# Parallel slot attention and gated feed-forward layer with 4-bit feed-forward weights

A Trainium2 kernel in Tile, and a series of changes to it. Each change is traced through the code, then its result is given.

The kernel normalises 2,048 tokens in four groups of 512 and adds to them an attention branch (32 steps, one per group and head pair) and a gated feed-forward branch whose weights are decoded on chip from 4-bit codes. Each iteration of the main loop collects events, most with a place from `POS`, sorts them by place and then by the order in which they were put, and calls `tick()` after each one. Matmuls are written at once in the event, while most of the vector, scalar and GpSimd work that follows sits in generators in `chains`, and each `tick()` advances every generator by one segment in the order of insertion. `need` ticks until given generators have finished, and `new` calls it for the generators registered on the tile whose slot is about to be taken. PSUM is one tag, `ps`, with eight slots; data dependencies between engines are synchronised by the tile framework from the order in which the code writes the instructions.

## The inputs

The reference program's inputs, by name, type and shape:

~~~text
L0_attn_hidden_states: float32 [8, 256, 256]
L0_attn_Wq: float32 [2048, 256]
L0_attn_Wk: float32 [2048, 256]
L0_attn_Wv: float32 [2048, 256]
L0_attn_Wg: float32 [2048, 256]
L0_attn_Wo: float32 [256, 2048]
L0_attn_Ws1: float32 [16, 256]
L0_attn_Ws2: float32 [1024, 16]
L0_attn_bs2: float32 [1024]
L0_attn_g_norm_weight: float32 [128]
L0_ffn_gate_W_packed: int32 [2048, 128]
L0_ffn_gate_scales: float32 [2048, 8]
L0_ffn_up_W_packed: int32 [2048, 128]
L0_ffn_up_scales: float32 [2048, 8]
L0_ffn_down_W_packed: int32 [256, 1024]
L0_ffn_down_scales: float32 [256, 64]
~~~

## The kernel

This version passes the check below.

~~~python
from contextlib import ExitStack
import numpy as np
import concourse.bass as bass
import concourse.tile as tile
from concourse import mybir
from concourse._compat import with_exitstack
from concourse.masks import make_identity, make_upper_triangular
F32 = mybir.dt.float32
I32 = mybir.dt.int32
AF = mybir.ActivationFunctionType
ALU = mybir.AluOpType
AX = mybir.AxisListType
PSUM = bass.MemoryType.PSUM
P = 128
B, T, D = 8, 256, 256
H, DK, M = 16, 128, 64
MLP = 2048
NTOK = B * T
G = 512
NG = NTOK // G
TC = G // P
EPS = 1e-5
CLAMP = 32.0
SCALE = DK ** -0.5
GELU_C = 0.7978845608028654
GELU_A = 0.044715
POS = {
    "scores": (0.0, 0.04),
    "turn": 0.07,
    "softmax": 0.15,
    "weights": (0.19, 0.22),
    "low": 0.2,
    "states": 0.3,
    "outputs": (0.3, 0.36),
    "back": (0.6, 0.66),
    "close": (0.1, 0.25),
    "rope": (0.36, 0.45, 0.54, 0.63),
    "sums": 0.55,
    "vg": (0.12, 0.3, 0.72, 0.85),
}
NORMS = {1: 1, 3: 2, 5: 3}
LAST = [1.8, 2.0]
DUE = [3, 6, 6, 7, 8, 9, 10, 11, 12, 12, 13, 14, 15, 16, 17, 18, 18, 19, 20, 21, 22, 23, 24]
@with_exitstack
def layer_kernel(ctx: ExitStack, tc: tile.TileContext, a: dict, out: bass.AP):
    nc = tc.nc
    const = ctx.enter_context(tc.tile_pool(name="const", bufs=1))
    ps_p = ctx.enter_context(tc.tile_pool(name="ps", bufs=8, space=PSUM))
    ln = ctx.enter_context(tc.tile_pool(name="ln", bufs=1))
    ff = ctx.enter_context(tc.tile_pool(name="ff", bufs=2))
    de = ctx.enter_context(tc.tile_pool(name="de", bufs=1))
    aw = ctx.enter_context(tc.tile_pool(name="aw", bufs=1))
    p1 = ctx.enter_context(tc.tile_pool(name="p1", bufs=1))
    p2 = ctx.enter_context(tc.tile_pool(name="p2", bufs=2))
    chains = []
    held = {}
    def need(*gens):
        while any(c in chains for c in gens):
            tick()
    def tick():
        for c in list(chains):
            if next(c, chains) is chains:
                chains.remove(c)
    def new(pool, shape, tag, bufs=1, dtype=F32):
        users = held.setdefault(tag, [])
        if len(users) >= bufs:
            need(*users[-bufs])
        t = pool.tile(shape, dtype, tag=tag, name=tag, bufs=bufs)
        users.append([])
        at_tag[id(t)] = t, users[-1]
        return t
    at_tag = {}
    def chain(gen, *tiles):
        chains.append(gen)
        for t in tiles:
            at_tag[id(t)][1].append(gen)
        return gen
    def bank():
        return new(ps_p, [P, 512], "ps", 8)
    res = const.tile([P, NTOK // P, D], F32, tag="res", name="res")
    xT = const.tile([P, 2, NTOK], F32, tag="xT", name="xT")
    ident = const.tile([P, P], F32, tag="ident", name="ident")
    mask = const.tile([P, 3 * P], F32, tag="mask", name="mask")
    tri, ones = mask[:, 0:P], mask[:, P : 2 * P]
    nhalf = const.tile([P, TC], F32, tag="nhalf", name="nhalf")
    bm2 = const.tile([P, 1], F32, tag="bm2", name="bm2")
    bm6 = const.tile([P, 1], F32, tag="bm6", name="bm6")
    cos = const.tile([P, T], F32, tag="cos", name="cos")
    sin = const.tile([P, T], F32, tag="sin", name="sin")
    w_s1 = const.tile([P, 2, 64], F32, tag="w_s1", name="w_s1")
    w_s2 = const.tile([64, H * M], F32, tag="w_s2", name="w_s2")
    one_at = const.tile([64, 1], F32, tag="one_at", name="one_at")
    gw = const.tile([P, 1], F32, tag="gw", name="gw")
    w_o = const.tile([P, H, D], F32, tag="w_o", name="w_o")
    w_gate = const.tile([P, 2, MLP], F32, tag="w_gate", name="w_gate")
    w_up = const.tile([P, 2, MLP], F32, tag="w_up", name="w_up")
    w_down = const.tile([P, 2, MLP], F32, tag="w_down", name="w_down")
    w_dn = w_down.rearrange("p n (c d) -> p (n c) d", d=D)
    steps = [(g, hp) for g in range(NG) for hp in range(H // 2)]
    N = len(steps)
    wts = {}
    def load_x(g):
        nc.sync.dma_start(
            out=res[:, g * TC : (g + 1) * TC, :],
            in_=a["x"][g * G : (g + 1) * G, :].rearrange("(i p) d -> p i d", p=P),
        )
    def load_w(n, k):
        if n < N:
            w = aw.tile([P, 2, 2, 2 * DK], F32, tag=f"wts{k}", name=f"wts{k}")
            nc.sync.dma_start(out=w, in_=a["wqkvg"][steps[n][1]][:, k : k + 2])
            wts[n, k] = w
    load_x(0)
    nc.sync.dma_start(out=w_s1.rearrange("p c f -> p (c f)"), in_=a["ws1"])
    nc.sync.dma_start(out=one_at, in_=a["one_at"])
    for r in (0, 32):
        nc.sync.dma_start(out=w_s2[r : r + 16, :], in_=a["ws2"])
        nc.sync.dma_start(out=w_s2[r + 16 : r + 17, :], in_=a["bs2"])
    load_w(0, 0)
    nc.sync.dma_start(out=cos, in_=a["cos"])
    nc.sync.dma_start(out=sin, in_=a["sin"])
    load_w(0, 2)
    make_identity(nc, ident)
    nc.gpsimd.memset(ones, 1.0)
    make_upper_triangular(nc, mask[:, 0:P])
    make_upper_triangular(nc, mask[:, 2 * P : 3 * P])
    nc.gpsimd.memset(nhalf, -0.5)
    nc.gpsimd.memset(bm2, -2.0)
    nc.gpsimd.memset(bm6, -6.0)
    ctx.enter_context(tc.manual_schedule())
    normed = {}
    def norm(g):
        st = ln.tile([P, TC, 6], F32, tag="st", name="st")
        mv = ln.tile([P, TC, 2], F32, tag="mv", name="mv")
        rstd = ln.tile([P, TC], F32, tag="rstd", name="rstd")
        for i in range(TC):
            nc.vector.bn_stats(st[:, i, :], res[:, g * TC + i, :])
            nc.vector.bn_aggr(mv[:, i, :], st[:, i, :])
        nc.vector.tensor_scalar(rstd, mv[:, :, 1], EPS, None, ALU.add)
        nc.gpsimd.tensor_tensor(rstd, rstd, nhalf, ALU.pow)
        yield
        for h in (0, 2):
            xn = ln.tile([P, 2, D], F32, tag="xn", name="xn")
            for i in range(2):
                nc.vector.tensor_scalar(
                    xn[:, i, :], res[:, g * TC + h + i, :], mv[:, h + i, 0:1],
                    rstd[:, h + i : h + i + 1], ALU.subtract, ALU.mult,
                )
            yield
            ps = bank()
            for c in range(2):
                for i in range(2):
                    nc.tensor.transpose(
                        ps[:, (2 * c + i) * P : (2 * c + i + 1) * P], xn[:, i, c::2], ident
                    )
            t = g * G + h * P
            nc.scalar.copy(xT[:, :, t : t + 2 * P], ps.rearrange("p (c t) -> p c t", c=2))
            yield
    LD, CH = 512, 256
    packed = {}
    parts = []
    def load_packed(m):
        if m < 12:
            pk = new(de, [P, LD], "pk", 2, I32)
            sc = new(de, [P, LD], "sc", 2)
            nc.sync.dma_start(out=pk, in_=a["codes"][m])
            nc.sync.dma_start(out=sc, in_=a["scales"][m])
            packed[m] = pk, sc
    def decode_next():
        m, o = len(parts) // 2, len(parts) % 2 * CH
        if o == 0:
            load_packed(m + 1)
        q, w = m // 3, (w_gate, w_up, w_down)[m % 3]
        pks, scs = packed[m]
        pk, sc = pks[:, o : o + CH], scs[:, o : o + CH]
        f = q * LD + o if m % 3 == 2 else o // CH * (MLP // 2) + q * CH
        w = w[:, :, f : f + CH]
        u, sg = (new(de, [P, 2, CH], k, 1, I32) for k in ("u", "sg"))
        ra, rb = (new(de, [P, 2, CH], k, 1) for k in ("ra", "rb"))
        def work():
            nc.vector.tensor_scalar(u[:, 0, :], pk, 7, None, ALU.bitwise_and)
            nc.vector.tensor_scalar(u[:, 1, :], pk, 4, 7, ALU.logical_shift_right, ALU.bitwise_and)
            yield
            nc.scalar.activation(ra, u, AF.Relu, bias=bm2, scale=0.5)
            nc.scalar.activation(rb, u, AF.Relu, bias=bm6)
            yield
            nc.vector.tensor_scalar(sg[:, 0, :], pk, 8, 28, ALU.bitwise_and, ALU.logical_shift_left)
            nc.vector.tensor_scalar(sg[:, 1, :], pk, 128, 24, ALU.bitwise_and, ALU.logical_shift_left)
            nc.gpsimd.tensor_tensor(ra, ra, rb, ALU.add)
            yield
            nc.vector.scalar_tensor_tensor(rb, u, 0.5, ra, ALU.mult, ALU.add)
            yield
            nc.gpsimd.tensor_tensor(rb, rb, sc.unsqueeze(1).to_broadcast([P, 2, CH]), ALU.mult)
            yield
            yield
            nc.vector.tensor_tensor(w.bitcast(I32), rb.bitcast(I32), sg, ALU.bitwise_xor)
        parts.append(chain(work(), pks, scs, u, sg, ra, rb))
    inter = {}
    done = {}
    left = 4 + H // 2 // 2
    def added(t):
        done[t] = done.get(t, 0) + 1
        if done[t] == left:
            nc.sync.dma_start(
                out=out[t * P : (t + 2) * P, :].rearrange("(i p) d -> p i d", p=P),
                in_=res[:, t : t + 2, :],
            )
    def add_to(t, ps):
        r = res[:, t : t + 2, :]
        nc.vector.tensor_tensor(r, ps, r, ALU.add)
        added(t)
        yield
    def blocks(q):
        return (2 * q, 2 * q + 1, 2 * q + 8, 2 * q + 9)
    def ffn_block(g, n):
        gs = slice(g * G, (g + 1) * G)
        ns = slice(n * P, (n + 1) * P)
        if g == 0 and n < 8 and n % 2 == 0:
            while len(parts) < 6 * (n // 2 + 1):
                decode_next()
                tick()
            need(*parts)
        pg = pgt = bank()
        for c in range(2):
            nc.tensor.matmul(
                pg, lhsT=w_gate[:, c, ns], rhs=xT[:, c, gs], start=c == 0, stop=c == 1
            )
        t = new(ff, [P, G], "t", 2)
        def gated():
            nc.scalar.activation(t, pg, AF.Square)
            yield
            nc.gpsimd.tensor_scalar(t, t, GELU_A, 1.0, ALU.mult, ALU.add)
            yield
            nc.vector.tensor_tensor(t, pg, t, ALU.mult)
            yield
            nc.scalar.activation(t, t, AF.Tanh, scale=GELU_C)
            yield
            nc.vector.scalar_tensor_tensor(t, t, 1.0, pg, ALU.add, ALU.mult)
        first = chain(gated(), pgt, t)
        yield
        pu = bank()
        for c in range(2):
            nc.tensor.matmul(
                pu, lhsT=w_up[:, c, ns], rhs=xT[:, c, gs], start=c == 0, stop=c == 1
            )
        it = new(ff, [P, G], "inter", 5)
        def both():
            while first in chains:
                yield
            nc.vector.scalar_tensor_tensor(it, t, 0.5, pu, ALU.mult, ALU.mult)
            yield
        inter[g, n] = it, chain(both(), t, it, pu)
    def ffn_down(g, q, i):
        need(*(inter[g, n][1] for n in blocks(q)))
        pst = bank()
        ps = pst.rearrange("p (i d) -> p i d", i=2)
        for k in range(2):
            for n in blocks(q):
                nc.tensor.matmul(
                    ps[:, k, :], lhsT=inter[g, n][0][:, (i + k) * P : (i + k + 1) * P],
                    rhs=w_dn[:, n, :], start=n == 2 * q, stop=n == 2 * q + 9,
                )
        chain(add_to(g * TC + i, ps), pst)
    def ffn():
        for q in range(4):
            for g in range(NG):
                for _ in normed.pop(g, ()):
                    pass
                for n in blocks(q):
                    yield from ffn_block(g, n)
                    yield
                for i in (0, 2):
                    ffn_down(g, q, i)
                    yield
    cos_b = cos.unsqueeze(1).to_broadcast([P, 2, T])
    sin_b = sin.unsqueeze(1).to_broadcast([P, 2, T])
    of = {n: {} for n in range(N)}
    rTs = {}
    def load_wo():
        nc.sync.dma_start(out=gw, in_=a["gw"])
        for h in range(0, H, 4):
            nc.sync.dma_start(out=w_o[:, h : h + 4, :], in_=a["wo"][:, h : h + 4, :])
    def scale_wo(h):
        nc.gpsimd.tensor_scalar(
            w_o[:, h : h + 4, :], w_o[:, h : h + 4, :], gw, 0.5, ALU.mult, ALU.mult
        )
    def low_rank(g):
        rT = p1.tile([64, G], F32, tag="rT", name="rT")
        ps = bank()
        for c in range(2):
            nc.tensor.matmul(
                ps[0:64, :], lhsT=w_s1[:, c, :], rhs=xT[:, c, g * G : (g + 1) * G],
                start=c == 0, stop=c == 1,
            )
        nc.scalar.activation(rT, ps[0:64, :], AF.Identity, bias=one_at)
        rTs[g] = rT
    def states(n):
        g, hp = steps[n]
        ms = slice(hp * P, (hp + 1) * P)
        rT, to = rTs[g], of[n]
        es = to["es"] = new(p1, [P, TC, P], "es")
        esT = to["esT"] = new(p2, [P, G], "esT", 2)
        ps, psT = bank(), bank()
        for i in range(TC):
            ts = slice(i * P, (i + 1) * P)
            nc.tensor.matmul(ps[:, ts], lhsT=rT[0:17, ts], rhs=w_s2[0:17, ms], start=True, stop=True)
            nc.tensor.matmul(
                psT[:, ts], lhsT=w_s2[32:49, ms], rhs=rT[32:49, ts], start=True, stop=True
            )
        def work():
            both = ((es.rearrange("p i m -> p (i m)"), ps), (esT, psT))
            for t, q in both:
                nc.vector.tensor_scalar(t, q, CLAMP, -CLAMP, ALU.min, ALU.max)
            yield
            for t, q in both:
                nc.scalar.activation(t, t, AF.Exp)
        to["states"] = chain(work(), ps, psT, es, esT)
    def sums(n):
        to = of[n]
        need(to["states"])
        es = to["es"]
        enz = to["enz"] = new(p1, [P, TC, P], "enz")
        pst = bank()
        ps = pst.rearrange("p (i m) -> p i m", m=P)
        nc.tensor.matmul(ps[:, 0::2, :], lhsT=tri, rhs=es[:, 0::2, :], start=True, stop=True)
        nc.tensor.matmul(ps[:, 1::2, :], lhsT=ones, rhs=es[:, 0::2, :], start=True, stop=False)
        nc.tensor.matmul(ps[:, 1::2, :], lhsT=tri, rhs=es[:, 1::2, :], start=False, stop=True)
        def work():
            for i in range(TC):
                nc.vector.reciprocal(enz[:, i, :], ps[:, i, :])
                yield
        to["sums"] = chain(work(), pst, enz)
    def rope(n, j, which):
        g, hp = steps[n]
        w = wts[n, 0][:, which, :, j * DK : (j + 1) * DK]
        ps = bank()
        for c in range(2):
            nc.tensor.matmul(
                ps, lhsT=w[:, c, :], rhs=xT[:, c, g * G : (g + 1) * G], start=c == 0, stop=c == 1
            )
        tag = "qk"[which]
        y = new(p2, [P, 2, T], tag, 2)
        z = new(p2, [P, 2, T], "z", 2)
        pv = ps.rearrange("p (b t) -> p b t", b=2)
        def work():
            nc.scalar.copy(z[0:64], pv[64:128])
            nc.scalar.copy(z[64:128], pv[0:64])
            nc.vector.tensor_tensor(y, pv, cos_b, ALU.mult)
            yield
            nc.gpsimd.tensor_tensor(z, z, sin_b, ALU.mult)
            nc.gpsimd.tensor_tensor(y, y, z, ALU.add)
        of[n][tag, j] = y, chain(work(), ps, y, z)
    def value(n, i):
        to = of[n]
        if i == 0:
            to["v"] = new(p2, [P, TC, 2 * DK], "v", 2)
        v, (pst, ps) = to["v"], vg(n, 0, i)
        def work():
            nc.scalar.copy(v[:, i : i + 2, :], ps)
            yield
        to["v", i] = chain(work(), pst, v)
    def gate(n, i):
        to = of[n]
        if i == 0:
            to["sg"] = new(p2, [P, TC, 2 * DK], "sgate", 2)
        s, (pst, ps) = to["sg"][:, i : i + 2, :], vg(n, 1, i)
        def work():
            nc.scalar.activation(s, ps, AF.Tanh, scale=0.5)
            yield
            nc.vector.scalar_tensor_tensor(s, s, 1.0, ps, ALU.add, ALU.mult)
        to["sg", i] = chain(work(), pst, to["sg"])
    def vg(n, which, i):
        g, w = steps[n][0], wts[n, 2]
        pst = bank()
        ps = pst.rearrange("p (i d) -> p i d", i=2)
        for k in range(2):
            tt = slice(g * G + (i + k) * P, g * G + (i + k + 1) * P)
            for c in range(2):
                nc.tensor.matmul(
                    ps[:, k, :], lhsT=xT[:, c, tt], rhs=w[:, which, c, :],
                    start=c == 0, stop=c == 1,
                )
        return pst, ps
    def masked(ts, pss):
        for t, ps in zip(ts, pss):
            nc.vector.tensor_tensor(t, ps[:, 0 : 3 * P], mask, ALU.mult)
        yield
    def scores(n, j):
        (q, qc), (k, kc) = of[n]["q", j], of[n]["k", j]
        need(qc, kc)
        pss, ats = [], []
        for b in range(2):
            ps = bank()
            nc.tensor.matmul(
                ps[:, 0:T], lhsT=k[:, b, 0:P], rhs=q[:, b, :], start=True, stop=True
            )
            nc.tensor.matmul(
                ps[:, T : T + P], lhsT=k[:, b, P:T], rhs=q[:, b, P:T], start=True, stop=True
            )
            pss.append(ps)
            ats.append(new(p2, [P, 3 * P], "at", 5))
        of[n]["at", j] = ats, chain(masked(ats, pss), *ats, *pss)
    def softmax(n):
        to = of[n]
        need(to["at", 0][1], to["at", 1][1], to["sums"])
        es, enz = to["es"], to["enz"]
        okt = bank()
        ok = okt.rearrange("p (i m) -> p i m", m=P)
        for j in range(2):
            for b in range(2):
                at, mj = to["at", j][0][b], slice(j * M, (j + 1) * M)
                nc.tensor.matmul(
                    ok[:, 2 * b, mj], lhsT=at[:, 0:P], rhs=es[:, 2 * b, mj],
                    start=True, stop=True,
                )
                nc.tensor.matmul(
                    ok[:, 2 * b + 1, mj], lhsT=at[:, P : 2 * P], rhs=es[:, 2 * b, mj],
                    start=True, stop=False,
                )
                nc.tensor.matmul(
                    ok[:, 2 * b + 1, mj], lhsT=at[:, 2 * P : 3 * P], rhs=es[:, 2 * b + 1, mj],
                    start=False, stop=True,
                )
        pr = to["pr"] = new(p1, [P, TC * 2, M], "pr")
        prf = pr.rearrange("p k m -> p (k m)")
        enzf = enz.rearrange("p i m -> p (i m)")
        mx = new(p2, [P, TC * 2], "mx", 2)
        sm = new(p2, [P, TC * 2], "smx", 2)
        eps = to["eps"] = new(p2, [P, TC * 2], "eps", 2)
        def work():
            nc.vector.tensor_tensor(prf, ok.rearrange("p i m -> p (i m)"), enzf, ALU.mult)
            nc.vector.tensor_reduce(mx, pr, AX.X, ALU.max)
            yield
            nc.gpsimd.tensor_tensor(
                pr, pr, mx.unsqueeze(2).to_broadcast([P, TC * 2, M]), ALU.subtract
            )
            yield
            nc.scalar.activation(prf, prf, AF.Exp, scale=SCALE)
            yield
            nc.vector.tensor_reduce(sm, pr, AX.X, ALU.add)
            nc.vector.scalar_tensor_tensor(eps, sm, EPS, sm, ALU.mult, ALU.mult)
            yield
            nc.gpsimd.tensor_tensor(prf, prf, enzf, ALU.mult)
        to["softmax"] = chain(work(), okt, enz, pr, mx, sm, eps)
    def turn(n):
        to = of[n]
        need(to["softmax"])
        prf = to["pr"].rearrange("p k m -> p (k m)")
        ps = bank()
        for i in range(TC):
            nc.tensor.transpose(ps[:, i * P : (i + 1) * P], prf[:, i * P : (i + 1) * P], ident)
        prT = to["prT"] = new(p1, [P, G], "prT")
        def work():
            nc.scalar.copy(prT, ps)
            yield
        to["turn"] = chain(work(), ps, prT, to["pr"])
    def weights(n, b):
        to = of[n]
        need(to["turn"])
        prT, esT = to["prT"], to["esT"]
        pss, wt = [bank(), bank()], []
        t0 = b * T
        for j in range(2):
            wt.append(new(p2, [P, 3 * P], "at", 5))
        for j in range(2):
            mj = slice(j * M, (j + 1) * M)
            nc.tensor.matmul(
                pss[j][:, 0:T], lhsT=esT[mj, t0 : t0 + P], rhs=prT[mj, t0 : t0 + T],
                start=True, stop=True,
            )
            nc.tensor.matmul(
                pss[j][:, T : T + P], lhsT=esT[mj, t0 + P : t0 + T], rhs=prT[mj, t0 + P : t0 + T],
                start=True, stop=True,
            )
        to["wt", b] = wt, chain(masked(wt, pss), *wt, *pss)
    def outputs(n, j):
        to = of[n]
        need(to["wt", 0][1], to["wt", 1][1], *(to[k, i] for k in ("v", "sg") for i in (0, 2)))
        v, sg, eps = to["v"], to["sg"], to["eps"]
        pot = bank()
        po = pot.rearrange("p (i d) -> p i d", d=DK)
        for b in range(2):
            w = to["wt", b][0][j]
            v0 = v[:, 2 * b, j * DK : (j + 1) * DK]
            v1 = v[:, 2 * b + 1, j * DK : (j + 1) * DK]
            nc.tensor.matmul(po[:, 2 * b, :], lhsT=w[:, 0:P], rhs=v0, start=True, stop=True)
            nc.tensor.matmul(
                po[:, 2 * b + 1, :], lhsT=w[:, P : 2 * P], rhs=v0, start=True, stop=False
            )
            nc.tensor.matmul(
                po[:, 2 * b + 1, :], lhsT=w[:, 2 * P : 3 * P], rhs=v1, start=False, stop=True
            )
        ss = new(p2, [P, TC], "ss", 2)
        og = new(p2, [P, TC, DK], "og", 2)
        def work():
            for i in range(TC):
                nc.scalar.activation(
                    og[:, i, :], po[:, i, :], AF.Square, accum_out=ss[:, i : i + 1]
                )
            yield
            nc.vector.scalar_tensor_tensor(ss, ss, 1.0 / DK, eps[:, j::2], ALU.mult, ALU.add)
            nc.gpsimd.tensor_tensor(ss, ss, nhalf, ALU.pow)
            yield
            yield
            for i in range(TC):
                nc.vector.scalar_tensor_tensor(
                    og[:, i, :], po[:, i, :], ss[:, i : i + 1],
                    sg[:, i, j * DK : (j + 1) * DK], ALU.mult, ALU.mult,
                )
        to["og", j] = og, chain(work(), pot, ss, og, eps, sg)
    def turn_back(n, j):
        og, c = of[n]["og", j]
        need(c)
        ps = bank()
        for i in range(TC):
            nc.tensor.transpose(ps[:, i * P : (i + 1) * P], og[:, i, :], ident)
        ogT = new(p2, [P, G], "ogT", 4)
        def work():
            nc.scalar.copy(ogT, ps)
            yield
        of[n]["ogT", j] = ogT, chain(work(), ps, ogT)
    def close(n, i):
        g, hp = steps[n]
        ogT = [of[m]["ogT", j] for m in (n - 1, n) for j in range(2)]
        need(*(c for _, c in ogT))
        pst = bank()
        ps = pst.rearrange("p (i d) -> p i d", i=2)
        for k in range(2):
            for hh in range(4):
                nc.tensor.matmul(
                    ps[:, k, :], lhsT=ogT[hh][0][:, (i + k) * P : (i + k + 1) * P],
                    rhs=w_o[:, (hp // 2) * 4 + hh, :], start=hh == 0, stop=hh == 3,
                )
        chain(add_to(g * TC + i, ps), pst)
    FIRST = 2
    banks = NG * (MLP // P * 2 + 8)
    weight = [0.0] * FIRST + [1.0] * (N - 1 - FIRST) + LAST
    feeding = ffn()
    due = DUE
    def norm_part(it):
        next(it, None)
    for _ in norm(0):
        pass
    load_packed(0)
    low_rank(0)
    states(0)
    tick()
    for j in range(2):
        for which in range(2):
            rope(0, j, which)
            tick()
            if j == 0 and which == 1:
                sums(0)
                tick()
    load_w(1, 0)
    fed = 0
    norms = {}
    sent = 0
    for n in range(N + 1):
        at = []
        def put(place, f, *args):
            at.append((place, len(at), f, args))
        if n < N:
            g, hp = steps[n]
            if n + 1 < N:
                if hp == 7:
                    put(POS["low"], low_rank, g + 1)
                put(POS["states"], states, n + 1)
                for k, (j, which) in enumerate(((0, 0), (0, 1), (1, 0), (1, 1))):
                    put(POS["rope"][k], rope, n + 1, j, which)
                put(POS["rope"][3], load_w, n + 2, 0)
                put(POS["sums"], sums, n + 1)
            for k, (f, i) in enumerate(((value, 0), (value, 2), (gate, 0), (gate, 2))):
                put(POS["vg"][k], f, n, i)
            put(POS["vg"][3], load_w, n + 1, 2)
            for j in range(2):
                put(POS["scores"][j], scores, n, j)
            put(POS["softmax"], softmax, n)
            if n == 1:
                put(0.5, load_wo)
            if n == 2:
                for h in range(0, H, 4):
                    put(0.3 + 0.04 * h, scale_wo, h)
            gn = NORMS.get(n)
            if gn:
                put(0.0, load_x, gn)
                it = norm(gn)
                normed[gn] = it
                for k in range(5):
                    put(0.3 + 0.12 * k, norm_part, it)
        if n:
            put(POS["turn"], turn, n - 1)
            for k in range(2):
                put(POS["weights"][k], weights, n - 1, k)
                put(POS["outputs"][k], outputs, n - 1, k)
                put(POS["back"][k], turn_back, n - 1, k)
            if n % 2 == 1 and n > 1:
                for k in range(2):
                    put(POS["close"][k], close, n - 2, 2 * k)
            if n == N:
                for k in range(2):
                    put(2.0, close, N - 1, 2 * k)
        upto = round(banks * sum(weight[: n + 1]) / sum(weight))
        for k in range(upto - fed):
            put((k + 0.5) / (upto - fed), lambda: next(feeding, None))
        fed = upto
        upto = due[n] if n < len(due) else 24
        for k in range(sent, upto):
            put((k - sent + 0.3) / (upto - sent), lambda k=k: k < len(parts) or decode_next())
        sent = max(sent, upto)
        for _, _, f, args in sorted(at, key=lambda e: e[:2]):
            f(*args)
            tick()
    while chains:
        tick()
def _tables():
    pos = np.arange(T, dtype=np.float32)
    inv = np.float32(1.0) / np.float32(10000.0) ** (
        np.arange(0, DK, 2, dtype=np.float32) / np.float32(DK)
    )
    ang = (pos[None, :] * inv[:, None].astype(np.float32)).astype(np.float32)
    c, s = np.cos(ang).astype(np.float32), np.sin(ang).astype(np.float32)
    return np.concatenate([c, c]), np.concatenate([-s, s])
def _layout(x):
    c = np.ascontiguousarray
    half = MLP // 2
    def pairs(ws):
        w = np.stack([w.T.reshape(P, 2, H // 2, 2 * DK) for w in ws])
        return c(w.transpose(3, 1, 0, 2, 4))
    def packed_in(w):
        return c(w.reshape(half, 2, -1).transpose(2, 1, 0).reshape(-1, MLP))
    def quarters(spread, of):
        ws = [packed_in(n[ff + w + of]).reshape(-1, 2, 4, 256) for w in ("gate", "up")]
        ws = [w.transpose(2, 0, 1, 3).reshape(4, -1, 512) for w in ws]
        w = n[ff + "down" + of]
        w = w.T.reshape(8, -1, D).transpose(1, 0, 2).reshape(-1, 4, 512)
        ws.append(w.transpose(1, 0, 2))
        return c(np.stack([[spread(w[q]) for w in ws] for q in range(4)]).reshape(12, P, 512))
    cos, sin = _tables()
    n = {k: np.asarray(v) for k, v in x.items()}
    at, ff = "L0_attn_", "L0_ffn_"
    return {
        "x": c(n[at + "hidden_states"].reshape(NTOK, D)),
        "wqkvg": pairs([n[at + w] for w in ("Wq", "Wk", "Wv", "Wg")]),
        "wo": c(n[at + "Wo"].T.reshape(H, DK, D).transpose(1, 0, 2)),
        "ws1": c(np.pad(n[at + "Ws1"].T.reshape(P, 2, 1, 16), [(0, 0)] * 3 + [(0, 16)]).repeat(2, 2).reshape(P, 128)),
        "one_at": (np.arange(64) % 32 == 16).astype(np.float32).reshape(64, 1),
        "ws2": c(n[at + "Ws2"].T),
        "bs2": c(n[at + "bs2"].reshape(1, H * M)),
        "gw": c(n[at + "g_norm_weight"].reshape(DK, 1)),
        "codes": quarters(lambda w: w, "_W_packed"),
        "scales": quarters(lambda w: w.repeat(16, 0), "_scales"),
        "cos": c(cos),
        "sin": c(sin),
    }
def kernel(**inputs):
    import concourse.bacc as bacc
    from concourse.bass_utils import run_bass_kernel_spmd
    nc = bacc.Bacc("TRN2", target_bir_lowering=False, num_devices=1)
    arrays, aps = {}, {}
    for name, v in _layout(inputs).items():
        key = f"in_{name}_dram"
        arrays[key] = v
        aps[name] = nc.dram_tensor(key, v.shape, mybir.dt.from_np(v.dtype), kind="ExternalInput").ap()
    out = nc.dram_tensor("out_0_dram", (NTOK, D), F32, kind="ExternalOutput").ap()
    with tile.TileContext(nc) as tc:
        layer_kernel(tc, aps, out)
    r = run_bass_kernel_spmd(nc, [arrays], core_ids=[0])
    return r.results[0]["out_0_dram"].reshape(B, T, D)
~~~

## The check

Each version is built for the chip and then run in the instruction-level simulator with its race detector on. The run must end, and the outputs must be finite and agree with the reference within bounds. A version can fail by a data race (a PSUM bank conflict among them), a semaphore race, a deadlock, NaN or inf, wrong values, a read of memory that it has not written, or a refusal by the build. The simulator fills memory that was never written with NaN and refuses most reads of bytes that still belong to an earlier tile. Tile gives a tile its slot at its first write; tiles of one tag take their slots in the order in which the code first writes them, while other ready work may be reordered; a deadlock over slots is found when the kernel is built.

## Change 1, to the kernel above

~~~diff
--- before.py
+++ after.py
@@ -506,31 +506,30 @@
                     og[:, i, :], po[:, i, :], ss[:, i : i + 1],
                     sg[:, i, j * DK : (j + 1) * DK], ALU.mult, ALU.mult,
                 )
-        to["og", j] = og, chain(work(), pot, ss, og, eps, sg)
+        to["og", j] = og, chain(work())
     def turn_back(n, j):
         og, c = of[n]["og", j]
         need(c)
         ps = bank()
         for i in range(TC):
             nc.tensor.transpose(ps[:, i * P : (i + 1) * P], og[:, i, :], ident)
-        ogT = new(p2, [P, G], "ogT", 4)
+        ogT = p2.tile([P, G], F32, tag="ogT", name="ogT", bufs=4)
         def work():
             nc.scalar.copy(ogT, ps)
             yield
-        of[n]["ogT", j] = ogT, chain(work(), ps, ogT)
+        of[n]["ogT", j] = ogT, chain(work())
     def close(n, i):
         g, hp = steps[n]
         ogT = [of[m]["ogT", j] for m in (n - 1, n) for j in range(2)]
         need(*(c for _, c in ogT))
-        pst = bank()
-        ps = pst.rearrange("p (i d) -> p i d", i=2)
+        ps = bank().rearrange("p (i d) -> p i d", i=2)
         for k in range(2):
             for hh in range(4):
                 nc.tensor.matmul(
                     ps[:, k, :], lhsT=ogT[hh][0][:, (i + k) * P : (i + k + 1) * P],
                     rhs=w_o[:, (hp // 2) * 4 + hh, :], start=hh == 0, stop=hh == 3,
                 )
-        chain(add_to(g * TC + i, ps), pst)
+        chain(add_to(g * TC + i, ps))
     FIRST = 2
     banks = NG * (MLP // P * 2 + 8)
     weight = [0.0] * FIRST + [1.0] * (N - 1 - FIRST) + LAST
~~~

The change stops registering the deferred work of `outputs`, `turn_back` and `close` against the tiles it uses, and allocates `ogT` straight from `p2`. Two things are to be checked: whether every deferred read of a `ps` bank in those functions is written before `bank()` lets a later tile take that slot, and whether each `ogT` slot is overwritten only after `close` has read it.

In `outputs`, `work()` has three `yield`s, so its fourth tick writes the last read of `po`. One tick follows each event, so that read stands after the third event that comes next. `scores`, `weights` and `states` take two banks per event and every other event one or none, so at most six later banks are taken by then. The slot of `pot` returns only with the eighth. `turn_back` writes `nc.scalar.copy(ogT, ps)` and `add_to` its `tensor_tensor` before the first `yield`, in the tick that ends their own event.

At odd `n`, `close(n - 2, ...)` reads the four `ogT` tiles of steps `n - 3` and `n - 2` at places 0.1 and 0.25, with matmuls written at once. The fifth tile comes from `turn_back(n - 1, 0)` at 0.6, after both. The last pair is closed at 2.0, and no `ogT` follows. `need(c)` in `turn_back` also finishes each `outputs` generator before the next iteration reuses `og`, `ss`, `eps` or `sgate`. Every slot is free when it is taken.

Verdict: it passes the check.

Result: the version passed the check.

## Change 2, to the kernel above

~~~diff
--- before.py
+++ after.py
@@ -15,6 +15,7 @@
 B, T, D = 8, 256, 256
 H, DK, M = 16, 128, 64
 MLP = 2048
+NQ = MLP // 32 // 8
 NTOK = B * T
 G = 512
 NG = NTOK // G
@@ -160,10 +161,23 @@
     parts = []
     def load_packed(m):
         if m < 12:
+            q, name = m // 3, ("gate", "up", "down")[m % 3]
             pk = new(de, [P, LD], "pk", 2, I32)
             sc = new(de, [P, LD], "sc", 2)
-            nc.sync.dma_start(out=pk, in_=a["codes"][m])
-            nc.sync.dma_start(out=sc, in_=a["scales"][m])
+            def of_quarter(ap):
+                if name == "down":
+                    return ap[:, q * LD : (q + 1) * LD]
+                return ap.rearrange("p (o f) -> p o f", o=2)[:, :, q * CH : (q + 1) * CH]
+            shape = (lambda t: t) if name == "down" else (
+                lambda t: t.rearrange("p (o f) -> p o f", o=2)
+            )
+            nc.sync.dma_start(out=shape(pk), in_=of_quarter(a[name]))
+            for r in range(8):
+                s8 = of_quarter(a[name + "_s"])[r : r + 1]
+                nc.sync.dma_start(
+                    out=shape(sc[16 * r : 16 * r + 16, :]),
+                    in_=s8.to_broadcast([16] + list(s8.shape[1:])),
+                )
             packed[m] = pk, sc
     def decode_next():
         m, o = len(parts) // 2, len(parts) % 2 * CH
@@ -279,10 +293,9 @@
         nc.sync.dma_start(out=gw, in_=a["gw"])
         for h in range(0, H, 4):
             nc.sync.dma_start(out=w_o[:, h : h + 4, :], in_=a["wo"][:, h : h + 4, :])
-    def scale_wo(h):
-        nc.gpsimd.tensor_scalar(
-            w_o[:, h : h + 4, :], w_o[:, h : h + 4, :], gw, 0.5, ALU.mult, ALU.mult
-        )
+            nc.gpsimd.tensor_scalar(
+                w_o[:, h : h + 4, :], w_o[:, h : h + 4, :], gw, 0.5, ALU.mult, ALU.mult
+            )
     def low_rank(g):
         rT = p1.tile([64, G], F32, tag="rT", name="rT")
         ps = bank()
@@ -552,6 +565,7 @@
                 sums(0)
                 tick()
     load_w(1, 0)
+    load_wo()
     fed = 0
     norms = {}
     sent = 0
@@ -575,11 +589,6 @@
             for j in range(2):
                 put(POS["scores"][j], scores, n, j)
             put(POS["softmax"], softmax, n)
-            if n == 1:
-                put(0.5, load_wo)
-            if n == 2:
-                for h in range(0, H, 4):
-                    put(0.3 + 0.04 * h, scale_wo, h)
             gn = NORMS.get(n)
             if gn:
                 put(0.0, load_x, gn)
@@ -628,13 +637,6 @@
         return c(w.transpose(3, 1, 0, 2, 4))
     def packed_in(w):
         return c(w.reshape(half, 2, -1).transpose(2, 1, 0).reshape(-1, MLP))
-    def quarters(spread, of):
-        ws = [packed_in(n[ff + w + of]).reshape(-1, 2, 4, 256) for w in ("gate", "up")]
-        ws = [w.transpose(2, 0, 1, 3).reshape(4, -1, 512) for w in ws]
-        w = n[ff + "down" + of]
-        w = w.T.reshape(8, -1, D).transpose(1, 0, 2).reshape(-1, 4, 512)
-        ws.append(w.transpose(1, 0, 2))
-        return c(np.stack([[spread(w[q]) for w in ws] for q in range(4)]).reshape(12, P, 512))
     cos, sin = _tables()
     n = {k: np.asarray(v) for k, v in x.items()}
     at, ff = "L0_attn_", "L0_ffn_"
@@ -647,8 +649,12 @@
         "ws2": c(n[at + "Ws2"].T),
         "bs2": c(n[at + "bs2"].reshape(1, H * M)),
         "gw": c(n[at + "g_norm_weight"].reshape(DK, 1)),
-        "codes": quarters(lambda w: w, "_W_packed"),
-        "scales": quarters(lambda w: w.repeat(16, 0), "_scales"),
+        "gate": packed_in(n[ff + "gate_W_packed"]),
+        "gate_s": packed_in(n[ff + "gate_scales"]),
+        "up": packed_in(n[ff + "up_W_packed"]),
+        "up_s": packed_in(n[ff + "up_scales"]),
+        "down": c(n[ff + "down_W_packed"].T.reshape(8, P, D).transpose(1, 0, 2).reshape(P, MLP)),
+        "down_s": c(n[ff + "down_scales"].T.reshape(8, NQ, D).transpose(1, 0, 2).reshape(NQ, MLP)),
         "cos": c(cos),
         "sin": c(sin),
     }
~~~

The change loads codes and scales from per-matrix arrays, broadcasting scale rows by DMA, and issues the `w_o` loads and scaling before the main loop. Two things are to be checked: whether `of_quarter` and `shape` put in `pk` and `sc` the columns and rows that `decode_next` expects, and whether each `w_o` slice is loaded and scaled once by `gw` before `close` reads it.

For gate and up, `packed_in` gives two halves of 1,024 columns. `of_quarter` takes columns `q * CH` to `(q + 1) * CH` of each half, and `shape(pk)` places them at 0–255 and 256–511. `decode_next` sends these two chunks to `256 * q` and `1024 + 256 * q`, the columns they came from. For down, columns `512 * q` onward go to `q * LD + o`. `NQ` is 8, so `down_s` has eight rows, and the removed `w.repeat(16, 0)`, which made `P` rows, shows that the gate and up scales have eight too; row `r` fills partitions `16 * r` to `16 * r + 15`, and eight rows cover all 128. The broadcast repeats only the source, which the Trainium skill's page "DMA: Bandwidth & Descriptors" allows. Codes and scales therefore match their destinations.

`load_wo()` is called once, before the loop, and both `put` calls for `load_wo` and `scale_wo` are gone. Its four passes cover heads 0–15 in disjoint slices, each a DMA followed by an in-place multiply by `gw` and 0.5, after the DMA of `gw`. The first `close` stands in iteration 3, so it reads slices that were loaded and scaled exactly once.

Verdict: it passes the check.

Result: the version passed the check.

## Change 3, to the kernel above

~~~diff
--- before.py
+++ after.py
@@ -172,8 +172,7 @@
         q, w = m // 3, (w_gate, w_up, w_down)[m % 3]
         pks, scs = packed[m]
         pk, sc = pks[:, o : o + CH], scs[:, o : o + CH]
-        f = q * LD + o if m % 3 == 2 else o // CH * (MLP // 2) + q * CH
-        w = w[:, :, f : f + CH]
+        w = w[:, :, q * LD + o : q * LD + o + CH]
         u, sg = (new(de, [P, 2, CH], k, 1, I32) for k in ("u", "sg"))
         ra, rb = (new(de, [P, 2, CH], k, 1) for k in ("ra", "rb"))
         def work():
~~~

The change makes `decode_next` write every decoded chunk at columns `q * LD + o`, for the gate and up matrices as for the down matrix. Two things are to be checked: whether the column order that `quarters` gives `codes` and `scales` matches these destinations, and whether the `w_gate` and `w_up` columns of each block in `blocks(q)` are decoded before `ffn_block` reads them.

`quarters` reshapes gate and up to `(-1, 2, 4, 256)` and moves the quarter axis to the front. Quarter `q` therefore holds columns `256 * q` to `256 * q + 255` of the first half of 1,024, and then the same range of the second half. The chunk with `o = 256` carries columns `1024 + 256 * q` onward, but now lands at `512 * q + 256`. That is a fault of values, which shows only when outputs are compared; a read fails before that.

`blocks(0)` is 0, 1, 8, 9. At `n = 0` the condition completes six parts, and `due[2]` is 6 as well. With the new destinations, these parts fill columns 0–511 of `w_gate`. Blocks 0 and 1 read columns 0–255, which are written. Block 8 fails `n < 8`, so it decodes nothing, and its slice `ns` is columns 1024–1151. Those belong to `q = 2`, part 12. Block 8 starts at the fifth feeding step, in iteration 2. Its first matmul uses `w_gate[:, c, ns]` as `lhsT` and reads columns that no part has written yet.

Verdict: it reads memory that it has not written, or goes out of bounds.

Result: the version read memory that it had not written, or went out of bounds.

~~~text
RuntimeError: Attempt to read data for sbuf tensor w_gate_93 (id: 20) accessed memory that's uninitialized
~~~
